# Host-side layout of the per-head, per-pair and expert weights, and the DRAM spill and reload of x1 by chunk

A Trainium2 kernel in raw Bass, reviewed for correctness before it was run.

## The reference

~~~python
import numpy as np
import jax
import jax.numpy as jnp
def _softmax(x, axis=-1):
    return jax.nn.softmax(x, axis=axis)
def _gelu(x):
    return jax.nn.gelu(x, approximate=True)
def _silu(x):
    return jax.nn.silu(x)
def _sigmoid(x):
    return jax.nn.sigmoid(x)
def _layernorm(x, axis=-1, eps=1e-05):
    m = jnp.mean(x, axis=axis, keepdims=True)
    v = jnp.var(x, axis=axis, keepdims=True)
    return (x - m) / jnp.sqrt(v + eps)
def _scatter_add(tgt, idx, src, axis=0):
    return tgt.at[idx].add(src)
def _segment_sum(src, seg, n):
    return jax.ops.segment_sum(src, seg, n)
kernel_name = 'mk_seq_postln_d1_jaxref_r8_73ab13'
def setup_inputs(seed: int=0):
    np.random.seed(seed)
    _w = jnp.asarray
    def _L0_attn_setup():
        import jax, jax.numpy as jnp
        import numpy as np
        HIDDEN = 256
        KEY = 256
        EPS = 1e-05
        key = jax.random.key(seed)
        k1, k2, k3 = jax.random.split(key, 3)
        B, S = (4, 256)
        x = jax.random.normal(k1, (B, S, HIDDEN), dtype=jnp.float32)
        bq = 1.0 / np.sqrt(HIDDEN)
        qkv = jax.random.uniform(k2, (HIDDEN, KEY * 3), minval=-bq, maxval=bq, dtype=jnp.float32)
        bo = 1.0 / np.sqrt(KEY)
        o_proj = jax.random.uniform(k3, (KEY, HIDDEN), minval=-bo, maxval=bo, dtype=jnp.float32)
        gamma = jnp.ones((HIDDEN,), dtype=jnp.float32)
        beta = jnp.zeros((HIDDEN,), dtype=jnp.float32)
        return {'x': x, 'qkv': qkv, 'o_proj': o_proj, 'gamma': gamma, 'beta': beta}
    _L0_attn_in = _L0_attn_setup()
    def _L0_ffn_setup():
        import jax, jax.numpy as jnp
        import numpy as np
        import math
        B, S, D = (2, 256, 256)
        H, HD = (16, 128)
        E, I = (4, 256)
        TOP_K = 2
        ROPE_THETA = 10000.0
        def _layernorm(x, w, b):
            mu = jnp.mean(x, axis=-1, keepdims=True)
            var = jnp.mean(jnp.square(x - mu), axis=-1, keepdims=True)
            return (x - mu) * jax.lax.rsqrt(var + 1e-05) * w + b
        def _rotate_half(x):
            x1, x2 = jnp.split(x, 2, axis=-1)
            return jnp.concatenate((-x2, x1), axis=-1)
        def _attention(h, wq, bq, wk, bk, wv, bv, wo, bo):
            b, s, _ = h.shape
            q = (h @ wq + bq).reshape(b, s, H, HD).transpose(0, 2, 1, 3)
            k = (h @ wk + bk).reshape(b, s, H, HD).transpose(0, 2, 1, 3)
            v = (h @ wv + bv).reshape(b, s, H, HD).transpose(0, 2, 1, 3)
            inv_freq = 1.0 / ROPE_THETA ** (jnp.arange(0, HD, 2, dtype=jnp.float32) / HD)
            freqs = jnp.arange(s, dtype=jnp.float32)[:, None] * inv_freq[None, :]
            emb = jnp.concatenate((freqs, freqs), axis=-1)
            cos = jnp.cos(emb)[None, None]
            sin = jnp.sin(emb)[None, None]
            q = q * cos + _rotate_half(q) * sin
            k = k * cos + _rotate_half(k) * sin
            scores = jnp.einsum('bhqd,bhkd->bhqk', q, k) / math.sqrt(HD)
            causal = jnp.tril(jnp.ones((s, s), bool))
            scores = jnp.where(causal[None, None], scores, jnp.finfo(jnp.float32).min)
            probs = jax.nn.softmax(scores.astype(jnp.float32), axis=-1).astype(q.dtype)
            out = jnp.einsum('bhqk,bhkd->bhqd', probs, v)
            out = out.transpose(0, 2, 1, 3).reshape(b, s, H * HD)
            return out @ wo + bo
        def _moe(h, w_gate, we1, be1, we2, be2):
            b, s, d = h.shape
            x = h.reshape(-1, d)
            t = x.shape[0]
            raw = jax.nn.softmax(x @ w_gate, axis=-1)
            top_vals, top_idx = jax.lax.top_k(raw, TOP_K)
            w = jax.nn.softmax(top_vals, axis=-1)
            comb = jnp.zeros((t, E), x.dtype).at[jnp.arange(t)[:, None], top_idx].add(w)
            hmid = jax.nn.gelu(jnp.einsum('td,edi->tei', x, we1) + be1[None], approximate=False)
            eout = jnp.einsum('tei,eid->ted', hmid, we2) + be2[None]
            out = jnp.einsum('te,ted->td', comb, eout)
            return out.reshape(b, s, d)
        key = jax.random.key(seed)
        ks = jax.random.split(key, 20)
        s = 0.02
        p = {'hidden_states': jax.random.normal(ks[0], (B, S, D), jnp.float32), 'wq': jax.random.normal(ks[1], (D, H * HD), jnp.float32) * s, 'bq': jnp.zeros((H * HD,), jnp.float32), 'wk': jax.random.normal(ks[2], (D, H * HD), jnp.float32) * s, 'bk': jnp.zeros((H * HD,), jnp.float32), 'wv': jax.random.normal(ks[3], (D, H * HD), jnp.float32) * s, 'bv': jnp.zeros((H * HD,), jnp.float32), 'wo': jax.random.normal(ks[4], (H * HD, D), jnp.float32) * s, 'bo': jnp.zeros((D,), jnp.float32), 'ln1_w': jnp.ones((D,), jnp.float32), 'ln1_b': jnp.zeros((D,), jnp.float32), 'ln2_w': jnp.ones((D,), jnp.float32), 'ln2_b': jnp.zeros((D,), jnp.float32), 'w_gate': jax.random.normal(ks[5], (D, E), jnp.float32) * s, 'we1': jax.random.normal(ks[6], (E, D, I), jnp.float32) * s, 'be1': jnp.zeros((E, I), jnp.float32), 'we2': jax.random.normal(ks[7], (E, I, D), jnp.float32) * s, 'be2': jnp.zeros((E, D), jnp.float32)}
        return p
    _L0_ffn_in = _L0_ffn_setup()
    _d = {'L0_attn_x': _L0_attn_in['x'], 'L0_attn_qkv': _L0_attn_in['qkv'], 'L0_attn_o_proj': _L0_attn_in['o_proj'], 'L0_attn_gamma': _L0_attn_in['gamma'], 'L0_attn_beta': _L0_attn_in['beta'], 'L0_ffn_wq': _L0_ffn_in['wq'], 'L0_ffn_bq': _L0_ffn_in['bq'], 'L0_ffn_wk': _L0_ffn_in['wk'], 'L0_ffn_bk': _L0_ffn_in['bk'], 'L0_ffn_wv': _L0_ffn_in['wv'], 'L0_ffn_bv': _L0_ffn_in['bv'], 'L0_ffn_wo': _L0_ffn_in['wo'], 'L0_ffn_bo': _L0_ffn_in['bo'], 'L0_ffn_ln1_w': _L0_ffn_in['ln1_w'], 'L0_ffn_ln1_b': _L0_ffn_in['ln1_b'], 'L0_ffn_ln2_w': _L0_ffn_in['ln2_w'], 'L0_ffn_ln2_b': _L0_ffn_in['ln2_b'], 'L0_ffn_w_gate': _L0_ffn_in['w_gate'], 'L0_ffn_we1': _L0_ffn_in['we1'], 'L0_ffn_be1': _L0_ffn_in['be1'], 'L0_ffn_we2': _L0_ffn_in['we2'], 'L0_ffn_be2': _L0_ffn_in['be2']}
    _x0 = _d['L0_attn_x']
    _d['L0_attn_x'] = jax.random.normal(jax.random.fold_in(jax.random.key(seed), 1), (2, 1024, 256), dtype=_x0.dtype)
    del _x0
    return _d
def reference(L0_attn_x, L0_attn_qkv, L0_attn_o_proj, L0_attn_gamma, L0_attn_beta, L0_ffn_wq, L0_ffn_bq, L0_ffn_wk, L0_ffn_bk, L0_ffn_wv, L0_ffn_bv, L0_ffn_wo, L0_ffn_bo, L0_ffn_ln1_w, L0_ffn_ln1_b, L0_ffn_ln2_w, L0_ffn_ln2_b, L0_ffn_w_gate, L0_ffn_we1, L0_ffn_be1, L0_ffn_we2, L0_ffn_be2):
    def _L0_attn_ref(x, qkv, o_proj, gamma, beta):
        import jax, jax.numpy as jnp
        import numpy as np
        HIDDEN = 256
        KEY = 256
        EPS = 1e-05
        residual = x
        mu = jnp.mean(x, axis=-1, keepdims=True)
        var = jnp.mean((x - mu) ** 2, axis=-1, keepdims=True)
        x_norm = (x - mu) / jnp.sqrt(var + EPS) * gamma + beta
        q = x_norm @ qkv[:, :KEY]
        k = x_norm @ qkv[:, KEY:2 * KEY]
        v = x_norm @ qkv[:, 2 * KEY:]
        scale = 1.0 / jnp.sqrt(jnp.float32(KEY))
        scores = jnp.einsum('bsk,btk->bst', q, k) * scale
        S_len = x.shape[1]
        causal = jnp.tril(jnp.ones((S_len, S_len), dtype=bool))
        scores = jnp.where(causal[None], scores, -jnp.inf)
        attn = jax.nn.softmax(scores, axis=-1)
        out = attn @ v
        out = out @ o_proj
        return out + residual
    def _L0_ffn_ref(hidden_states, wq, bq, wk, bk, wv, bv, wo, bo, ln1_w, ln1_b, ln2_w, ln2_b, w_gate, we1, be1, we2, be2):
        import jax, jax.numpy as jnp
        import numpy as np
        import math
        B, S, D = (2, 256, 256)
        H, HD = (16, 128)
        E, I = (4, 256)
        TOP_K = 2
        ROPE_THETA = 10000.0
        def _layernorm(x, w, b):
            mu = jnp.mean(x, axis=-1, keepdims=True)
            var = jnp.mean(jnp.square(x - mu), axis=-1, keepdims=True)
            return (x - mu) * jax.lax.rsqrt(var + 1e-05) * w + b
        def _rotate_half(x):
            x1, x2 = jnp.split(x, 2, axis=-1)
            return jnp.concatenate((-x2, x1), axis=-1)
        def _attention(h, wq, bq, wk, bk, wv, bv, wo, bo):
            b, s, _ = h.shape
            q = (h @ wq + bq).reshape(b, s, H, HD).transpose(0, 2, 1, 3)
            k = (h @ wk + bk).reshape(b, s, H, HD).transpose(0, 2, 1, 3)
            v = (h @ wv + bv).reshape(b, s, H, HD).transpose(0, 2, 1, 3)
            inv_freq = 1.0 / ROPE_THETA ** (jnp.arange(0, HD, 2, dtype=jnp.float32) / HD)
            freqs = jnp.arange(s, dtype=jnp.float32)[:, None] * inv_freq[None, :]
            emb = jnp.concatenate((freqs, freqs), axis=-1)
            cos = jnp.cos(emb)[None, None]
            sin = jnp.sin(emb)[None, None]
            q = q * cos + _rotate_half(q) * sin
            k = k * cos + _rotate_half(k) * sin
            scores = jnp.einsum('bhqd,bhkd->bhqk', q, k) / math.sqrt(HD)
            causal = jnp.tril(jnp.ones((s, s), bool))
            scores = jnp.where(causal[None, None], scores, jnp.finfo(jnp.float32).min)
            probs = jax.nn.softmax(scores.astype(jnp.float32), axis=-1).astype(q.dtype)
            out = jnp.einsum('bhqk,bhkd->bhqd', probs, v)
            out = out.transpose(0, 2, 1, 3).reshape(b, s, H * HD)
            return out @ wo + bo
        def _moe(h, w_gate, we1, be1, we2, be2):
            b, s, d = h.shape
            x = h.reshape(-1, d)
            t = x.shape[0]
            raw = jax.nn.softmax(x @ w_gate, axis=-1)
            top_vals, top_idx = jax.lax.top_k(raw, TOP_K)
            w = jax.nn.softmax(top_vals, axis=-1)
            comb = jnp.zeros((t, E), x.dtype).at[jnp.arange(t)[:, None], top_idx].add(w)
            hmid = jax.nn.gelu(jnp.einsum('td,edi->tei', x, we1) + be1[None], approximate=False)
            eout = jnp.einsum('tei,eid->ted', hmid, we2) + be2[None]
            out = jnp.einsum('te,ted->td', comb, eout)
            return out.reshape(b, s, d)
        a = _attention(_layernorm(hidden_states, ln1_w, ln1_b), wq, bq, wk, bk, wv, bv, wo, bo)
        h = hidden_states + a
        m = _moe(_layernorm(h, ln2_w, ln2_b), w_gate, we1, be1, we2, be2)
        return h + m
    x = L0_attn_x
    x = _layernorm(x + _L0_attn_ref(x, L0_attn_qkv, L0_attn_o_proj, L0_attn_gamma, L0_attn_beta), axis=-1)
    x = _layernorm(x + _L0_ffn_ref(x, L0_ffn_wq, L0_ffn_bq, L0_ffn_wk, L0_ffn_bk, L0_ffn_wv, L0_ffn_bv, L0_ffn_wo, L0_ffn_bo, L0_ffn_ln1_w, L0_ffn_ln1_b, L0_ffn_ln2_w, L0_ffn_ln2_b, L0_ffn_w_gate, L0_ffn_we1, L0_ffn_be1, L0_ffn_we2, L0_ffn_be2), axis=-1)
    return x
_drawn_inputs = setup_inputs
def setup_inputs(seed=0):
    import zlib
    import numpy as np
    out = dict(_drawn_inputs(seed))
    spreads = {'L0_attn_gamma': (1.0, 0.6),
     'L0_attn_beta': (0.0, 0.542),
     'L0_ffn_bq': (0.0, 0.8),
     'L0_ffn_bk': (0.0, 0.8),
     'L0_ffn_bv': (0.0, 0.1),
     'L0_ffn_bo': (0.0, 0.1),
     'L0_ffn_ln1_w': (1.0, 0.6),
     'L0_ffn_ln1_b': (0.0, 0.531),
     'L0_ffn_ln2_w': (1.0, 0.6),
     'L0_ffn_ln2_b': (0.0, 0.8),
     'L0_ffn_be1': (0.0, 0.8),
     'L0_ffn_be2': (0.0, 0.284)}
    factors = {'L0_ffn_wq': 8.0, 'L0_ffn_wk': 8.0, 'L0_ffn_wv': 2.768, 'L0_ffn_we1': 2.771}
    for name, (base, spread) in spreads.items():
        noise = np.random.default_rng([zlib.crc32(name.encode()), seed]).standard_normal(out[name].shape)
        drawn = base * np.exp(spread * noise) if base else spread * noise
        out[name] = jnp.asarray(drawn.astype(out[name].dtype))
    for name, factor in factors.items():
        out[name] = (out[name] * factor).astype(out[name].dtype)
    return out
~~~

## The kernel before

This version passed the check below.

Parts that the change does not touch are left out, as marked.

~~~python
from contextlib import ExitStack
import numpy as np
import concourse.bass as bass
from concourse import mybir
F32 = mybir.dt.float32
F32R = mybir.dt.float32r
BF16 = mybir.dt.bfloat16
ALU = mybir.AluOpType
ACT = mybir.ActivationFunctionType
AX = mybir.AxisListType
P = 128
BATCH, T, D = 2, 1024, 256
NT = T // P
KD = D // P
HEADS, HD = 16, 128
PAIRS = HEADS // 2
EXPERTS, INNER = 4, 256
EPS = 1e-5
CH = 512
NC = T // CH
TC = CH // P
MASKED = -1e30
ABOVE_ALL = 3e38
S1_SCALE = 1.0 / 16.0
ROOT_SCALE = float(HD ** -0.25)
THETA = 10000.0
UNITS = 2 + BATCH * HEADS
LAST = UNITS - 1
HEAD_UNITS = range(2, UNITS)
# ... lines 30 to 43 left out
VALUES = values_of(LAST) + 1
QK_JC = ((0, 0), (1, 0), (0, 1), (1, 1))
TG = [[i + 1] if i < 4 else [4, i - 3] for i in range(NT)]
LN_VECTORS = (0, 0, 1, 1, 2, 2)
LN_JOBS = 6
END_JOB = 6
LAST_EXPERT = (BATCH - 1, NC * EXPERTS - 1)
SCALED = (3, 2)
TAIL = ((0, 1), (2,), (3,))
VEC_ROWS = 68
class Event:
    def __init__(self, sem, order, step=1):
        self.sem, self.step, self.signalled = sem, step, 0
        self.place = {key: n for n, key in enumerate(order)}
    def at(self, *key):
        return (self.place[key] + 1) * self.step
    def up(self, *key):
        assert self.place[key] == self.signalled, key
        self.signalled += 1
        return self.step
class Steps:
    def __init__(self, sem):
        self.sem, self.n = sem, 0
    def next(self):
        self.n += 1
        return self.n
def build(nc, A):
    with ExitStack() as ctx:
        def sb(name, shape, dt=F32):
            return ctx.enter_context(nc.sbuf_tensor(name, shape, dt))
        def sem(name):
            return ctx.enter_context(nc.semaphore(name))
        def event(name, order, step=1):
            return Event(sem(name), list(order), step)
        spill = nc.dram_tensor("x1_rows", (BATCH, T, D), F32).ap()
        ps_s = ctx.enter_context(nc.psum_tensor("ps_s", [P, 4, CH], F32))
        ps_t = ctx.enter_context(nc.psum_tensor("ps_t", [P, 2, CH], F32))
        ps_m = ctx.enter_context(nc.psum_tensor("ps_m", [P, 2, CH], F32))
        ident = sb("ident", [P, P])
        causal = sb("causal", [P, T], BF16)
        minus_half = sb("minus_half", [P, 2 * TC])
        zero = sb("zero", [P, 1])
        held = sb("held", [P, 1])
        rope = sb("rope", [P, 2, T])
        cos_t, sin_t = rope[:, 0, :], rope[:, 1, :]
        x1_back = rope[:, :, :].rearrange("p a (t d) -> p (a t) d", d=D)
        vec = sb("vec", [P, VEC_ROWS])
        ln_w = vec[:, 0:6].rearrange("p (m k) -> p m k", k=KD)
        ln_b = vec[:, 6:12].rearrange("p (m k) -> p m k", k=KD)
        be1 = vec[:, 12:20].rearrange("p (e i) -> p e i", i=2)
        bv = vec[:, 20:36]
        w_gate = sb("w_gate", [P, KD, EXPERTS])
        bqk = sb("bqk", [P, 2, HEADS])
        bo = sb("bo", [P, D])
        bv_sum = sb("bv_sum", [P, D])
# ... lines 99 to 101 left out
        bob = sb("bob", [P, 1, D])
        hT_hi = sb("hT_hi", [P, BATCH, KD, T], F32R)
        hT_lo = sb("hT_lo", [P, BATCH, KD, T], F32R)
        acc = sb("acc", [P, BATCH, NT, D])
        qk_hi = sb("qk_hi", [P, 2, 2, T], F32R)
        qk_lo = sb("qk_lo", [P, 2, 2, T], F32R)
        v_hi = sb("v_hi", [P, 2, NT, D], F32R)
        v_lo = sb("v_lo", [P, 2, NT, D], F32R)
        pT_hi = sb("pT_hi", [P, NT, CH], F32R)
        pT_lo = sb("pT_lo", [P, NT, CH], F32R)
        oT_hi = sb("oT_hi", [P, CH], F32R)
        oT_lo = sb("oT_lo", [P, CH], F32R)
        prob_s = sb("prob_s", [P, 10 * P])
        prob_b = sb("prob_b", [P, 2, T])
        nothing = prob_b[:, 0, 0:P]
        out_st = prob_b[:, :, :].rearrange("p a (t d) -> p (a t) d", d=D)
        work = sb("work", [P, 7, CH])
        qb, qs, qc = work[:, 0:2, :], work[:, 2:4, :], work[:, 4:7, :]
        gelu = work[:, 0:2, :]
        be2 = work[:, 4:6, :].rearrange("p a (e n) -> p (a e) n", n=D)
        attn_st = work[:, 0:4, :]
        wst = sb("wst", [P, 2, CH])
        wqk_st = wst[:, 0, :].rearrange("p (j k n) -> p j k n", j=2, k=KD)
        wv_st = wst[:, 1, :].rearrange("p (k n) -> p k n", k=KD)
        wo_st = sb("wo_st", [P, D])
        wqk_hi = sb("wqk_hi", [P, 2, 2, KD, HD], F32R)
        wqk_lo = sb("wqk_lo", [P, 2, 2, KD, HD], F32R)
        wv_hi = sb("wv_hi", [P, KD, D], F32R)
        wv_lo = sb("wv_lo", [P, KD, D], F32R)
        wo_hi = sb("wo_hi", [P, 2, D], F32R)
        wo_lo = sb("wo_lo", [P, 2, D], F32R)
        rows = sb("rows", [P, TC, D])
        hf = sb("hf", [P, KD, CH])
        stats = sb("stats", [P, NC, TC, 6])
        mv = sb("mv", [P, NC, TC, 2])
        var = sb("var", [P, NC, 2, TC])
        recip = sb("recip", [P, NC, TC])
        rstd = sb("rstd", [P, NC, 2, TC])
        nmr = sb("nmr", [P, NC, TC])
        nmax = sb("nmax", [P, 2, NT])
        rsum = sb("rsum", [P, 2, NT])
        rinv = sb("rinv", [P, 2, NT])
        logit = sb("logit", [P, NT, EXPERTS])
        prob4 = sb("prob4", [P, NT, EXPERTS])
        beats = sb("beats", [P, NT, EXPERTS, EXPERTS])
        rank = sb("rank", [P, NT, EXPERTS])
        is1 = sb("is1", [P, NT, EXPERTS])
        is2 = sb("is2", [P, NT, EXPERTS])
        g1 = sb("g1", [P, NT, 1])
        g2 = sb("g2", [P, NT, 1])
        g3 = sb("g3", [P, NT, 1])
        g4 = sb("g4", [P, NT, 1])
        e21 = sb("e21", [P, NT, 1])
        comb = sb("comb", [P, BATCH, NT, EXPERTS])
        heads4 = [(u, x) for u in HEAD_UNITS for x in range(4)]
        all4 = [(u, x) for u in range(UNITS) for x in range(4)]
        tiles8 = [(u, i) for u in range(UNITS) for i in range(NT)]
        t_groups = [(u, i, j) for u in range(UNITS) for i in range(NT) for j in range(len(TG[i]))]
        outs2 = [(u, c) for u in HEAD_UNITS for c in range(NC)]
        outs4 = [(u, c, g) for u in HEAD_UNITS for c in range(NC) for g in range(2)]
        first4 = [(u, c, g) for u in range(2) for c in range(NC) for g in range(2)]
        v_groups = [(s, g) for s in range(VALUES) for g in range(4)]
        jobs = [(job, c) for job in range(END_JOB + BATCH) for c in range(NC)][:-1]
        ln_tiles = [(job, c, k) for job in range(LN_JOBS) for c in range(NC) for k in range(KD)]
        later = [key for key in ln_tiles if key[0] >= 1]
        pair_halves = [(p, h) for p in range(PAIRS) for h in range(2)]
        chunks = [(b, c) for b in range(BATCH) for c in range(NC)]
        mids = [(b, n) for b in range(BATCH) for n in range(16)]
        we_pieces = [(m, e) for m in (2, 1) for e in range(EXPERTS)]
        const_done = sem("const_done")
        nothing_done = sem("nothing_done")
        x_ld = {(b, c, g): sem(f"x_ld_{b}{c}{g}") for b, c in chunks for g in range(2)}
        bo_ld = sem("bo_ld")
        w_attn_ld = [sem(f"w_attn_ld_{m}") for m in range(2)]
# ... lines 176 to 189 left out
        ln_links = Steps(sem("ln_links"))
        ln_var = event("ln_var", jobs)
        ln_rstd = event("ln_rstd", jobs)
        ln_nmr = event("ln_nmr", [key for key in jobs if key[0] >= 5])
        ln_x1 = event("ln_x1", [(*key, t) for key in jobs if key[0] in (2, 3) for t in range(TC)])
        rows_dve = event("rows_dve", [(*key, t) for key in jobs if key[0] in (0, 1, 4) for t in range(TC)])
        rows_act = event("rows_act", [(*key, t) for key in jobs if key[0] in (2, 3, 5) for t in range(TC)])
        tail_var = [sem(f"tail_var_{g}") for g in range(len(TAIL))]
        tail_rstd = [sem(f"tail_rstd_{g}") for g in range(len(TAIL))]
        tail_rows_done = [sem(f"tail_rows_done_{g}") for g in range(len(TAIL))]
        rows_end = event("rows_end", [(*key, t) for key in jobs if key[0] >= END_JOB for t in range(TC)])
        ln_mm = event("ln_mm", ln_tiles)
        ln_f = event("ln_f", ln_tiles)
        hT_lo_dve = event("hT_lo_dve", ln_tiles[:4])
        hT_hi_act = event("hT_hi_act", later)
        hT_lo_pool = event("hT_lo_pool", later)
        doubled = event("doubled", chunks)
        spilled = {key: sem(f"spilled_{key[0]}{key[1]}") for key in chunks}
        x1_ld = event("x1_ld", [(b,) for b in range(BATCH)], 16)
        x1_added = event("x1_added", chunks)
        bob_mm = sem("bob_mm")
        bv_links = Steps(sem("bv_links"))
        bv_added = event("bv_added", pair_halves)
        bv_hi_done = sem("bv_hi_done")
        bv_lo_done = sem("bv_lo_done")
        bob_done = sem("bob_done")
        bob_added = event("bob_added", chunks)
        wqk_ld = event("wqk_ld", pair_halves, 32)
        wqk_hi_done = event("wqk_hi_done", pair_halves)
        wqk_lo_done = event("wqk_lo_done", pair_halves)
        wv_ld = event("wv_ld", [(p,) for p in range(PAIRS)], 16)
        wv_hi_done = event("wv_hi_done", [(p,) for p in range(PAIRS)])
        wv_lo_done = event("wv_lo_done", [(p,) for p in range(PAIRS)])
        wo_ld = event("wo_ld", pair_halves, 16)
        wo_hi_done = event("wo_hi_done", pair_halves)
        wo_lo_done = event("wo_lo_done", pair_halves)
        qk_mm = event("qk_mm", all4)
        first_hi = event("first_hi", all4[:8])
        first_lo = event("first_lo", all4[:8])
        qb_done = event("qb_done", heads4)
        swapped = [event(f"swapped_{s}", [(u, x) for u, x in heads4 if x % 2 == s], 32) for s in range(2)]
        sin_done = event("sin_done", heads4)
        cos_done = event("cos_done", heads4)
        rope_done = event("rope_done", heads4)
        qk_hi_done = event("qk_hi_done", heads4)
        qk_lo_done = event("qk_lo_done", heads4)
# ... lines 236 to 247 left out
        o_lo = event("o_lo", outs2)
        rinv_done = event("rinv_done", [(u, c) for u in range(UNITS) for c in range(NC)])
        wo_mm = event("wo_mm", outs4)
        acc_done = event("acc_done", first4 + outs4)
        we_ld = [event(f"we_ld_{s}", [(m, e) for m, e in we_pieces if e % 2 == s], 16) for s in range(2)]
        we_hi = event("we_hi", we_pieces)
        we_lo = event("we_lo", we_pieces)
        gate_mm = event("gate_mm", chunks)
        gate_got = event("gate_got", chunks)
        gate_links = Steps(sem("gate_links"))
        gate_in = event("gate_in", [(b, n) for b in range(BATCH) for n in range(2)])
        gate_exp = event("gate_exp", [(b, n) for b in range(BATCH) for n in range(2)])
        gated = event("gated", [(b,) for b in range(BATCH)])
        mid_mm = event("mid_mm", mids)
        gelu_done = event("gelu_done", mids)
# ... lines 263 to 273 left out
        tail_stored = sem("tail_stored")
        stored = [event(f"stored_{c}", [(b,) for b in range(BATCH)], 32) for c in range(NC)]
        def flat(x):
            return x.rearrange("p a n -> p (a n)")
        def rows_event(job):
# ... lines 279 to 302 left out
        def t_bank(u, i, j):
            return ps_t[:, t_mm.place[u, i, j] % 2, :]
        def tiles_of(c):
            return slice(TC * c, TC * (c + 1))
        scaled = prob_s[:, 0:T]
# ... lines 308 to 312 left out
        def we1_part(n, e, k):
            return flat((qk_hi, qk_lo)[n][:, 0])[:, (2 * e + k) * INNER:(2 * e + k + 1) * INNER]
        def we2_part(n, e, k):
            return (v_hi, v_lo)[n][:, 0, 2 * e + k, :]
# ... lines 317 to 335 left out
        def _(pe):
            freed = {"gate": gate_got, "pv": o_lo, "pvs": acc_done, "wo": acc_done, "mid": gelu_done}
            def take_bank(*use):
                n = len(shared)
                if n >= 2:
                    kind, *key = list(shared)[n - 2]
                    if kind == "q":
                        empty = first_lo if key[0] < 2 else cos_done
                    elif kind == "v":
                        empty = v_lo_done
                    elif kind == "ln":
                        empty = hT_hi_act
                    elif kind == "fold":
                        empty = None
                        pe.wait_ge(fold_lo[key[0]], 1)
                    elif kind == "bob":
                        empty = None
# ... lines 353 to 355 left out
                    if empty:
                        pe.wait_ge(empty.sem, empty.at(*key))
                shared[use] = n
                return ps_m[:, n % 2, :]
            def product(out, lhs, rhs, first, last):
                for k, (x, y) in enumerate(((0, 0), (0, 1), (1, 0))):
                    ins = pe.matmul(out, lhs[x], rhs[y], start=first and k == 0, stop=last and k == 2)
                return ins
# ... lines 364 to 463 left out
            def scores(u, i):
# ... lines 465 to 475 left out
                pieces = score_bank(u, i)
                for first, key, width in pieces:
                    out = all_scores[:, first:first + width]
                    keys = slice(key, key + width)
                    if u < 2:
                        for j in range(KD):
# ... lines 482 to 487 left out
            def transposes(u, i):
                pe.wait_ge(exp_done.sem, exp_done.at(u, i))
                for j, size in enumerate(TG[i]):
                    m = t_mm.place[u, i, j]
                    if m >= 2:
# ... lines 493 to 511 left out
            def outputs(u, c):
# ... lines 513 to 517 left out
                for j in range(tiles):
# ... lines 519 to 521 left out
                    slot = j + (4 if c == 0 else 0)
                    vals = slice(h * HD, (h + 1) * HD)
                    last = product(out[:, off:CH], (v_hi[:, s, j, vals], v_lo[:, s, j, vals]),
                                   (pT_hi[:, slot, off:CH], pT_lo[:, slot, off:CH]), j == 0, j == tiles - 1)
# ... lines 526 to 543 left out
            def gate_logits(b, c):
# ... lines 545 to 548 left out
                for t in range(TC):
                    for k in range(KD):
                        last = pe.matmul(out[:, t * EXPERTS:(t + 1) * EXPERTS], hf[:, k, t * P:(t + 1) * P],
                                         w_gate[:, k, :], start=(k == 0), stop=(k == KD - 1))
                last.then_inc(gate_mm.sem, gate_mm.up(b, c))
            def expert_in(b, u):
                c, e = u // EXPERTS, u % EXPERTS
                if e == 0:
                    await_hT(4 + b, c)
# ... lines 558 to 566 left out
            def expert_out(b, u):
                e = u % EXPERTS
                if b == 0 and u < EXPERTS:
                    pe.wait_ge(we_lo.sem, we_lo.at(2, e))
                if (b, u) != LAST_EXPERT:
# ... lines 572 to 859 left out
        def _(act):
# ... lines 861 to 866 left out
            def high_bias_row():
                act.wait_ge(bv_added.sem, bv_added.at(PAIRS - 1, 1))
                act.activation(bv_hi[:, :], bv_sum[:, :], ACT.Copy).then_inc(bv_hi_done, 1)
            def high_fold(m):
# ... lines 871 to 977 left out
            def high_qk_weights(p, h):
                act.wait_ge(wqk_ld.sem, wqk_ld.at(p, h))
                if p:
                    act.wait_ge(qk_mm.sem, qk_mm.at(unit_of(p - 1, 1, h), 3))
                act.activation(wqk_hi[:, h].rearrange("p j k n -> p (j k n)"), wst[:, 0, :], ACT.Copy,
                               scale=ROOT_SCALE).then_inc(wqk_hi_done.sem, wqk_hi_done.up(p, h))
            def high_v_weights(p):
                act.wait_ge(wv_ld.sem, wv_ld.at(p))
                act.wait_ge(v_mm.sem, v_mm.at(2 * p + 1, 3))
                act.activation(flat(wv_hi[:, :, :]), wst[:, 1, :],
# ... lines 988 to 1017 left out
            def high_expert(m, e):
                act.wait_ge(we_ld[e % 2].sem, we_ld[e % 2].at(m, e))
                if e == 0:
                    if m == 2:
                        act.wait_ge(pv_mm.sem, pv_mm.at(LAST - 2, 1))
                    else:
                        act.wait_ge(s_mm.sem, s_mm.at(LAST - 1, NT - 1))
                act.activation(we_dst(m, e, 0), wst[:, e % 2, :], ACT.Copy).then_inc(we_hi.sem, we_hi.up(m, e))
            def gelu_mid(b, n):
                act.wait_ge(mid_mm.sem, mid_mm.at(b, n))
# ... lines 1028 to 1031 left out
                act.activation(gelu[:, n % 2, :], m_bank("mid", b, n), ACT.Gelu,
                               bias=be1[:, n // 2 % EXPERTS, n % 2:n % 2 + 1]).then_inc(gelu_done.sem, gelu_done.up(b, n))
            def high_mid(b, n):
                u = n // 2
# ... lines 1036 to 1372 left out
        def _(dve):
# ... lines 1374 to 1376 left out
            def low_fold(m):
                dve.wait_ge(fold_hi[m], 1)
                hi, lo = (wo_hi, wo_lo) if m == 3 else (wv_hi, wv_lo)
                dve.scalar_tensor_tensor(flat(lo[:, :, :]), m_bank("fold", m), S1_SCALE if m == 3 else 1.0,
                                         flat(hi[:, :, :]).bitcast(F32), ALU.mult, ALU.subtract).then_inc(fold_lo[m], 1)
            def half_stats(g):
                dve.wait_ge(x_ld[0, 0, g], 16)
# ... lines 1384 to 1559 left out
            def invert(u, c):
                dve.wait_ge(exp_done.sem, exp_done.at(u, TC * c + TC - 1))
                dve.reciprocal(rinv[:, u % 2, tiles_of(c)], rsum[:, u % 2, tiles_of(c)]).then_inc(
                    rinv_done.sem, rinv_done.up(u, c))
            def accumulate(u, c, g):
# ... lines 1565 to 1571 left out
                else:
                    before = same_rows_before(u)
                    if before is None:
                        dve.wait_ge(ln_x1.sem, ln_x1.at(2 + b, c, 2 * g + 1))
                        dve.wait_ge(spilled[b, c], 16)
                    else:
                        dve.wait_ge(acc_done.sem, acc_done.at(before, c, g))
# ... lines 1579 to 1585 left out
            def gate_copy(b, c):
                dve.wait_ge(gate_mm.sem, gate_mm.at(b, c))
                dve.tensor_copy(logit[:, tiles_of(c), :], m_bank("gate", b, c)[:, 0:TC * EXPERTS].rearrange(
                    "p (t e) -> p t e", e=EXPERTS)).then_inc(gate_got.sem, gate_got.up(b, c))
            def gating_1(b):
                wide = [P, NT, EXPERTS]
# ... lines 1592 to 1595 left out
            def gating_2(b):
# ... lines 1597 to 1601 left out
                for a in range(EXPERTS):
# ... lines 1603 to 1605 left out
                    if a + 1 < EXPERTS:
                        last = dve.tensor_tensor(beats[:, :, a + 1:, a],
                                                 prob4[:, :, a:a + 1].to_broadcast([P, NT, EXPERTS - 1 - a]),
                                                 prob4[:, :, a + 1:], ALU.is_ge)
                link(last, gate_links)
# ... lines 1611 to 1618 left out
            def gating_3(b):
                wide = [P, NT, EXPERTS]
                dve.wait_ge(gate_exp.sem, gate_exp.at(b, 1))
                link(dve.tensor_scalar(g2[:, :, :], e21[:, :, :], 1.0, None, ALU.add), gate_links)
# ... lines 1623 to 1627 left out
            def mix_tile(t):
                b, (c, e) = LAST_EXPERT[0], (NC - 1, EXPERTS - 1)
                if t == 2:
                    dve.wait_ge(tile_mm, 1)
# ... lines 1632 to 1636 left out
                tile = TC * c + t
                ins = dve.scalar_tensor_tensor(acc[:, b, tile, :], out,
                                               comb[:, b, tile, e:e + 1], acc[:, b, tile, :], ALU.mult, ALU.add)
                if t == 2:
                    ins.then_inc(tile_mixed, 1)
                else:
                    ins.then_inc(mixed.sem, mixed.up(b, 15))
            def mix(b, u, g):
                c, e, n = u // EXPERTS, u % EXPERTS, 2 * u + g
                bank = ps_s[:, n % 4, :]
                dve.wait_ge(out_mm.sem, out_mm.at(b, n))
                if (b, c) != (BATCH - 1, NC - 1) or e not in SCALED:
                    if n == 0 and b == 0:
                        dve.wait_ge(be2_ld, 16)
                    halves = bank.rearrange("p (t d) -> p t d", d=D)
                    link(dve.tensor_tensor(halves, halves, be2[:, e:e + 1, :].to_broadcast([P, 2, D]), ALU.add), mix_links)
                if e == 0:
                    dve.wait_ge(gated.sem, gated.at(b))
                    dve.wait_ge(x1_added.sem, x1_added.at(b, c))
                    if c and b:
                        dve.wait_ge(bias_added.sem, bias_added.at(SCALED[-1]))
                else:
                    dve.wait_ge(mixed.sem, mixed.at(b, n - 2))
                for t in range(2):
                    tile = TC * c + 2 * g + t
                    last = dve.scalar_tensor_tensor(acc[:, b, tile, :], bank[:, t * D:(t + 1) * D],
                                                    comb[:, b, tile, e:e + 1], acc[:, b, tile, :], ALU.mult, ALU.add)
                last.then_inc(mixed.sem, mixed.up(b, n))
            def start():
# ... lines 1666 to 1985 left out
        def _(pool):
# ... lines 1987 to 2001 left out
            def ln_power(job, c):
# ... lines 2003 to 2008 left out
                n = 2 if job in (2, 3) else 1
                pool.tensor_tensor(flat(rstd[:, c, 0:n, :]), flat(var[:, c, 0:n, :]), minus_half[:, 0:n * TC],
                                   ALU.pow).then_inc(ln_rstd.sem, ln_rstd.up(job, c))
            def half_power(g):
# ... lines 2013 to 2034 left out
            def low_v_weights(p):
                pool.wait_ge(wv_hi_done.sem, wv_hi_done.at(p))
                pool.tensor_tensor(flat(wv_lo[:, :, :]), wst[:, 1, :], flat(wv_hi[:, :, :]).bitcast(F32),
                                   ALU.subtract).then_inc(wv_lo_done.sem, wv_lo_done.up(p))
            def low_o_weights(p, h):
# ... lines 2040 to 2055 left out
                cols = slice(c * CH, (c + 1) * CH)
                pool.wait_ge(qk_hi_done.sem, qk_hi_done.at(u, x))
                pool.tensor_tensor(qk_lo[:, u % 2, j, cols], qc[:, ring3(u, x), :], qk_hi[:, u % 2, j, cols].bitcast(F32),
                                   ALU.subtract).then_inc(qk_lo_done.sem, qk_lo_done.up(u, x))
            def low_expert(m, e):
                pool.wait_ge(we_hi.sem, we_hi.at(m, e))
                pool.tensor_tensor(we_dst(m, e, 1), wst[:, e % 2, :], we_dst(m, e, 0).bitcast(F32),
                                   ALU.subtract).then_inc(we_lo.sem, we_lo.up(m, e))
            def add_row(b, c):
                if b == 0 and c == 0:
                    pool.wait_ge(bob_done, 1)
                pool.wait_ge(acc_done.sem, acc_done.at(unit_of(PAIRS - 1, b, 1), c, 1))
                x = acc[:, b, tiles_of(c), :]
                pool.tensor_tensor(x, x, bob[:, :, :].to_broadcast([P, TC, D]),
                                   ALU.add).then_inc(bob_added.sem, bob_added.up(b, c))
            def add_x1(b, c):
                ready = rows_event(4 + b)
                pool.wait_ge(ready.sem, ready.at(4 + b, c, TC - 1))
                pool.wait_ge(x1_ld.sem, x1_ld.at(b))
                if (b, c) == (0, 0):
                    pool.wait_ge(gate_in.sem, gate_in.at(0, 1))
                x = flat(acc[:, b, tiles_of(c), :])
                pool.tensor_tensor(x, x, flat(x1_back[:, tiles_of(c), :]),
                                   ALU.add).then_inc(x1_added.sem, x1_added.up(b, c))
            def add_scaled(e):
                b, c = LAST_EXPERT[0], NC - 1
                pool.wait_ge(bias_scaled.sem, bias_scaled.at(e))
                if e == SCALED[0]:
                    pool.wait_ge(x1_added.sem, x1_added.at(b, c))
                else:
                    pool.wait_ge(bias_added.sem, bias_added.at(SCALED[0]))
                x = flat(acc[:, b, tiles_of(c), :])
                pool.tensor_tensor(x, x, scaled, ALU.add).then_inc(bias_added.sem, bias_added.up(e))
            def low_mid(b, n):
                pool.wait_ge(mid_hi_done.sem, mid_hi_done.at(b, n))
                u = n // 2
                pool.tensor_tensor(mid_part(1, u, n % 2), gelu[:, n % 2, :], mid_part(0, u, n % 2).bitcast(F32),
# ... lines 2093 to 2241 left out
            ends()
        @block.sync
        def _(sp):
            def load_x(b, c):
                for g in range(2):
                    part = slice(TC * c + 2 * g, TC * c + 2 * g + 2)
                    sp.dma_start(acc[:, b, part, :], A["x_tiles"][b, c, :, 2 * g:2 * g + 2, :]).then_inc(x_ld[b, c, g], 16)
            def load_half(g):
                part = slice(2 * g, 2 * g + 2)
                sp.dma_start(acc[:, 0, part, :], A["x_tiles"][0, 0, :, part, :]).then_inc(x_ld[0, 0, g], 16)
            def load_first():
                sp.dma_start(attn_st[:, 0:2, :], A["attn_w"][:, 0:2, :]).then_inc(w_attn_ld[0], 16)
            def load_rest():
                sp.dma_start(attn_st[:, 2:4, :], A["attn_w"][:, 2:4, :]).then_inc(w_attn_ld[1], 16)
            def load_rope():
                for dst, src in ((cos_t, A["rope_cos"]), (sin_t, A["rope_sin"])):
                    sp.dma_start(dst, src).then_inc(rope_ld, 16)
            def load_qk_weights(p, h):
                cols = slice((2 * p + h) * HD, (2 * p + h + 1) * HD)
                if (p, h) != (0, 0):
                    sp.wait_ge(wqk_lo_done.sem, wqk_lo_done.place[p, h])
                for j, name in enumerate(("wq", "wk")):
                    sp.dma_start(wqk_st[:, j], A["L0_ffn_" + name][:, cols].rearrange("(k p) n -> p k n", p=P)).then_inc(wqk_ld.sem, 16)
                wqk_ld.up(p, h)
            def load_v_weights(p):
                cols = slice(2 * p * HD, 2 * (p + 1) * HD)
                if p:
                    sp.wait_ge(wv_lo_done.sem, p)
                sp.dma_start(wv_st, A["L0_ffn_wv"][:, cols].rearrange("(k p) n -> p k n", p=P)).then_inc(wv_ld.sem, wv_ld.up(p))
            def load_o_weights(p, h):
                n = wo_ld.place[p, h]
                if n:
                    sp.wait_ge(wo_lo_done.sem, n)
                    sp.wait_ge(bv_added.sem, n)
                sp.dma_start(wo_st[:, :], A["L0_ffn_wo"][(2 * p + h) * HD:(2 * p + h + 1) * HD, :]).then_inc(wo_ld.sem, wo_ld.up(p, h))
            def swap(u, x):
                sp.wait_ge(qb_done.sem, qb_done.at(u, x))
                before = q_before(u, x, 2)
                if before:
                    sp.wait_ge(rope_done.sem, rope_done.at(*before))
                half = HD // 2
                sp.dma_start(qs[0:half, x % 2, :], qb[half:HD, x % 2, :]).then_inc(swap_of(u, x).sem, 16)
                sp.dma_start(qs[half:HD, x % 2, :], qb[0:half, x % 2, :]).then_inc(swap_of(u, x).sem, 16)
                swap_of(u, x).up(u, x)
            def dram_rows(x, b, c):
                return x[b].rearrange("(t p) d -> p t d", p=P)[:, tiles_of(c), :]
            def keep_x1(b, c):
                sp.wait_ge(ln_x1.sem, ln_x1.at(2 + b, c, TC - 1))
                sp.dma_start(dram_rows(spill, b, c), acc[:, b, tiles_of(c), :]).then_inc(spilled[b, c], 16)
            def load_x1(b):
                for c in range(NC):
                    sp.wait_ge(spilled[b, c], 16)
                if b == 0:
                    sp.wait_ge(rope_done.sem, rope_done.at(LAST, 3))
                else:
                    sp.wait_ge(x1_added.sem, x1_added.at(0, 1))
                sp.dma_start(x1_back, spill[b].rearrange("(t p) d -> p t d", p=P)).then_inc(x1_ld.sem, x1_ld.up(b))
            def load_expert(m, e):
                n = we_hi.place[m, e]
                if n >= 2:
                    sp.wait_ge(we_lo.sem, n - 1)
                else:
                    sp.wait_ge(wqk_lo_done.sem, wqk_lo_done.at(PAIRS - 1, 1))
                    sp.wait_ge(wv_lo_done.sem, wv_lo_done.at(PAIRS - 1))
                src = A["L0_ffn_we1" if m == 1 else "L0_ffn_we2"][e].rearrange("(k p) n -> p k n", p=P)
                sp.dma_start(wst[:, e % 2, :].rearrange("p (k n) -> p k n", k=KD), src).then_inc(we_ld[e % 2].sem, we_ld[e % 2].up(m, e))
            def load_be2():
                sp.wait_ge(qk_lo_done.sem, qk_lo_done.at(LAST, 3))
                sp.dma_start(flat(be2), A["L0_ffn_be2"].rearrange("e n -> (e n)").partition_broadcast(P)).then_inc(be2_ld, 16)
            def store(b, c):
                for g in range(2):
                    sp.wait_ge(rows_end.sem, rows_end.at(END_JOB + b, c, 2 * g + 1))
                    sp.dma_start(dram_rows(A["out"], b, c)[:, 2 * g:2 * g + 2, :],
                                 out_st[:, TC * c + 2 * g:TC * c + 2 * g + 2, :]).then_inc(stored[c].sem, 16)
                stored[c].up(b)
            def store_tail(g):
                b, c = LAST_EXPERT[0], NC - 1
                first, end = TAIL[g][0], TAIL[g][-1] + 1
                sp.wait_ge(tail_rows_done[g], 1)
                sp.dma_start(dram_rows(A["out"], b, c)[:, first:end, :],
                             out_st[:, TC * c + first:TC * c + end, :]).then_inc(tail_stored, 16)
            def finish():
                sp.wait_ge(stored[0].sem, stored[0].at(1))
                sp.wait_ge(stored[1].sem, stored[1].at(0))
                sp.wait_ge(tail_stored, 16 * len(TAIL))
            def load_vectors():
                sp.dma_start(bo[:, :], A["L0_ffn_bo"].partition_broadcast(P)).then_inc(bo_ld, 16)
                for k in range(KD):
                    sp.dma_start(w_gate[:, k, :], A["L0_ffn_w_gate"][k * P:(k + 1) * P, :]).then_inc(moe_ld, 16)
            def start():
                load_half(0)
# ... lines 2333 to 2359 left out
            def head(u):
                n, p, r = u + 1, pair_of(u), (u - 2) % 4
                swap(n, 0)
                if r == 0 and p + 1 < PAIRS:
                    load_qk_weights(p + 1, 0)
                    load_v_weights(p + 1)
# ... lines 2366 to 2371 left out
                if r == 3:
                    load_o_weights(p + 1, 1)
            def ends():
                swap(LAST - 1, 0)
                load_expert(2, 0)
                swap(LAST - 1, 1)
                load_expert(2, 1)
                swap(LAST - 1, 2)
                swap(LAST - 1, 3)
                swap(LAST, 0)
                load_expert(2, 3)
                load_expert(2, 2)
                swap(LAST, 1)
                swap(LAST, 2)
                swap(LAST, 3)
                load_expert(1, 0)
                load_expert(1, 1)
                load_expert(1, 2)
                load_x1(0)
                load_x1(1)
                load_expert(1, 3)
                load_be2()
                store(0, 0)
                store(0, 1)
                store(1, 0)
                store_tail(1)
                store_tail(0)
                store_tail(2)
                finish()
            start()
            for u in range(3, LAST - 2):
                head(u)
            ends()
_INS = ["L0_ffn_wq", "L0_ffn_wk", "L0_ffn_wv", "L0_ffn_wo", "L0_ffn_bo", "L0_ffn_w_gate", "L0_ffn_we1", "L0_ffn_we2",
        "L0_ffn_be2"]
_COLUMNS = ["L0_attn_gamma", "L0_ffn_ln1_w", "L0_ffn_ln2_w", "L0_attn_beta", "L0_ffn_ln1_b", "L0_ffn_ln2_b",
            "L0_ffn_be1", "L0_ffn_bv", "L0_ffn_bq", "L0_ffn_bk"]
def _by_partition(rows):
    return np.asarray(rows).reshape(-1, P, rows.shape[-1]).transpose(1, 0, 2)
def _laid_out(inputs):
    q, k, v = (np.asarray(inputs["L0_attn_qkv"])[:, m * D:(m + 1) * D].T for m in range(3))
    tiles = [_by_partition(w) for w in (q, k, v, inputs["L0_attn_o_proj"])]
    return {
        "x_tiles": np.asarray(inputs["L0_attn_x"]).reshape(BATCH, NC, TC, P, D).transpose(0, 1, 3, 2, 4),
        "attn_w": np.stack(tiles, axis=1).reshape(P, 4, KD * D),
        "vectors": np.concatenate([np.asarray(inputs[n]).reshape(-1, P) for n in _COLUMNS]).T,
    }
def _rope_tables():
    inv = (np.float32(1.0) / np.float32(THETA) ** (np.arange(0, HD, 2, dtype=np.float32) / np.float32(HD))).astype(np.float32)
    angle = np.concatenate([inv, inv])[:, None] * np.arange(T, dtype=np.float32)[None, :]
    sign = np.where(np.arange(HD) < HD // 2, -1.0, 1.0).astype(np.float32)[:, None]
    return np.cos(angle).astype(np.float32), (np.sin(angle) * sign).astype(np.float32)
def kernel(**inputs):
    import concourse.bacc as bacc
    from concourse.bass_utils import run_bass_kernel_spmd
    nc = bacc.Bacc("TRN2", target_bir_lowering=False, num_devices=1, dynamic_dma_scratch_size=1024)
    arrays, dram = {}, {}
    cos, sin = _rope_tables()
    for name, a in [(n, inputs[n]) for n in _INS] + [*_laid_out(inputs).items(), ("rope_cos", cos), ("rope_sin", sin)]:
        a = np.ascontiguousarray(a)
        arrays[f"in_{name}"] = a
        dram[name] = nc.dram_tensor(f"in_{name}", a.shape, mybir.dt.from_np(a.dtype), kind="ExternalInput").ap()
    dram["out"] = nc.dram_tensor("out_rows", (BATCH, T, D), F32, kind="ExternalOutput").ap()
# ... lines 2435 to 2438 left out
~~~

## The change

The change makes the weight and spill DMAs contiguous. Query and key weights, value weights and expert weights are rearranged on the host into partition-major blocks, so each staging load is one DMA of 2 KiB per partition and the query/key pair needs one DMA instead of two. The x1 rows are spilled to DRAM in the same partition-major form. They come back one chunk of four tiles at a time, each chunk with its own semaphore, so the second batch's first chunk can be fetched as soon as the first batch's first chunk has been added.

~~~diff
--- before.py
+++ after.py
@@ -74,9 +74,9 @@
         def sem(name):
             return ctx.enter_context(nc.semaphore(name))
         def event(name, order, step=1):
             return Event(sem(name), list(order), step)
-        spill = nc.dram_tensor("x1_rows", (BATCH, T, D), F32).ap()
+        spill = nc.dram_tensor("x1_rows", (BATCH, NC, P, TC * D), F32).ap()
         ps_s = ctx.enter_context(nc.psum_tensor("ps_s", [P, 4, CH], F32))
         ps_t = ctx.enter_context(nc.psum_tensor("ps_t", [P, 2, CH], F32))
         ps_m = ctx.enter_context(nc.psum_tensor("ps_m", [P, 2, CH], F32))
         ident = sb("ident", [P, P])
@@ -121,9 +121,8 @@
         be2 = work[:, 4:6, :].rearrange("p a (e n) -> p (a e) n", n=D)
         attn_st = work[:, 0:4, :]
         wst = sb("wst", [P, 2, CH])
         wqk_st = wst[:, 0, :].rearrange("p (j k n) -> p j k n", j=2, k=KD)
-        wv_st = wst[:, 1, :].rearrange("p (k n) -> p k n", k=KD)
         wo_st = sb("wo_st", [P, D])
         wqk_hi = sb("wqk_hi", [P, 2, 2, KD, HD], F32R)
         wqk_lo = sb("wqk_lo", [P, 2, 2, KD, HD], F32R)
         wv_hi = sb("wv_hi", [P, KD, D], F32R)
@@ -204,18 +203,18 @@
         hT_hi_act = event("hT_hi_act", later)
         hT_lo_pool = event("hT_lo_pool", later)
         doubled = event("doubled", chunks)
         spilled = {key: sem(f"spilled_{key[0]}{key[1]}") for key in chunks}
-        x1_ld = event("x1_ld", [(b,) for b in range(BATCH)], 16)
+        x1_ld = {key: sem(f"x1_ld_{key[0]}{key[1]}") for key in chunks}
         x1_added = event("x1_added", chunks)
         bob_mm = sem("bob_mm")
         bv_links = Steps(sem("bv_links"))
         bv_added = event("bv_added", pair_halves)
         bv_hi_done = sem("bv_hi_done")
         bv_lo_done = sem("bv_lo_done")
         bob_done = sem("bob_done")
         bob_added = event("bob_added", chunks)
-        wqk_ld = event("wqk_ld", pair_halves, 32)
+        wqk_ld = event("wqk_ld", pair_halves, 16)
         wqk_hi_done = event("wqk_hi_done", pair_halves)
         wqk_lo_done = event("wqk_lo_done", pair_halves)
         wv_ld = event("wv_ld", [(p,) for p in range(PAIRS)], 16)
         wv_hi_done = event("wv_hi_done", [(p,) for p in range(PAIRS)])
@@ -2070,9 +2069,9 @@
                                    ALU.add).then_inc(bob_added.sem, bob_added.up(b, c))
             def add_x1(b, c):
                 ready = rows_event(4 + b)
                 pool.wait_ge(ready.sem, ready.at(4 + b, c, TC - 1))
-                pool.wait_ge(x1_ld.sem, x1_ld.at(b))
+                pool.wait_ge(x1_ld[b, c], 16)
                 if (b, c) == (0, 0):
                     pool.wait_ge(gate_in.sem, gate_in.at(0, 1))
                 x = flat(acc[:, b, tiles_of(c), :])
                 pool.tensor_tensor(x, x, flat(x1_back[:, tiles_of(c), :]),
@@ -2256,19 +2255,15 @@
             def load_rope():
                 for dst, src in ((cos_t, A["rope_cos"]), (sin_t, A["rope_sin"])):
                     sp.dma_start(dst, src).then_inc(rope_ld, 16)
             def load_qk_weights(p, h):
-                cols = slice((2 * p + h) * HD, (2 * p + h + 1) * HD)
                 if (p, h) != (0, 0):
                     sp.wait_ge(wqk_lo_done.sem, wqk_lo_done.place[p, h])
-                for j, name in enumerate(("wq", "wk")):
-                    sp.dma_start(wqk_st[:, j], A["L0_ffn_" + name][:, cols].rearrange("(k p) n -> p k n", p=P)).then_inc(wqk_ld.sem, 16)
-                wqk_ld.up(p, h)
+                sp.dma_start(wst[:, 0, :], A["head_qk"][2 * p + h]).then_inc(wqk_ld.sem, wqk_ld.up(p, h))
             def load_v_weights(p):
-                cols = slice(2 * p * HD, 2 * (p + 1) * HD)
                 if p:
                     sp.wait_ge(wv_lo_done.sem, p)
-                sp.dma_start(wv_st, A["L0_ffn_wv"][:, cols].rearrange("(k p) n -> p k n", p=P)).then_inc(wv_ld.sem, wv_ld.up(p))
+                sp.dma_start(wst[:, 1, :], A["pair_v"][p]).then_inc(wv_ld.sem, wv_ld.up(p))
             def load_o_weights(p, h):
                 n = wo_ld.place[p, h]
                 if n:
                     sp.wait_ge(wo_lo_done.sem, n)
@@ -2286,26 +2281,25 @@
             def dram_rows(x, b, c):
                 return x[b].rearrange("(t p) d -> p t d", p=P)[:, tiles_of(c), :]
             def keep_x1(b, c):
                 sp.wait_ge(ln_x1.sem, ln_x1.at(2 + b, c, TC - 1))
-                sp.dma_start(dram_rows(spill, b, c), acc[:, b, tiles_of(c), :]).then_inc(spilled[b, c], 16)
-            def load_x1(b):
-                for c in range(NC):
-                    sp.wait_ge(spilled[b, c], 16)
+                sp.dma_start(spill[b, c], flat(acc[:, b, tiles_of(c), :])).then_inc(spilled[b, c], 16)
+            def load_x1(b, c):
+                sp.wait_ge(spilled[b, c], 16)
                 if b == 0:
                     sp.wait_ge(rope_done.sem, rope_done.at(LAST, 3))
                 else:
-                    sp.wait_ge(x1_added.sem, x1_added.at(0, 1))
-                sp.dma_start(x1_back, spill[b].rearrange("(t p) d -> p t d", p=P)).then_inc(x1_ld.sem, x1_ld.up(b))
+                    sp.wait_ge(x1_added.sem, x1_added.at(0, c))
+                sp.dma_start(flat(x1_back[:, tiles_of(c), :]), spill[b, c]).then_inc(x1_ld[b, c], 16)
             def load_expert(m, e):
                 n = we_hi.place[m, e]
                 if n >= 2:
                     sp.wait_ge(we_lo.sem, n - 1)
                 else:
                     sp.wait_ge(wqk_lo_done.sem, wqk_lo_done.at(PAIRS - 1, 1))
                     sp.wait_ge(wv_lo_done.sem, wv_lo_done.at(PAIRS - 1))
-                src = A["L0_ffn_we1" if m == 1 else "L0_ffn_we2"][e].rearrange("(k p) n -> p k n", p=P)
-                sp.dma_start(wst[:, e % 2, :].rearrange("p (k n) -> p k n", k=KD), src).then_inc(we_ld[e % 2].sem, we_ld[e % 2].up(m, e))
+                sp.dma_start(wst[:, e % 2, :], A["expert_1" if m == 1 else "expert_2"][e]).then_inc(
+                    we_ld[e % 2].sem, we_ld[e % 2].up(m, e))
             def load_be2():
                 sp.wait_ge(qk_lo_done.sem, qk_lo_done.at(LAST, 3))
                 sp.dma_start(flat(be2), A["L0_ffn_be2"].rearrange("e n -> (e n)").partition_broadcast(P)).then_inc(be2_ld, 16)
             def store(b, c):
@@ -2386,10 +2380,12 @@
                 swap(LAST, 3)
                 load_expert(1, 0)
                 load_expert(1, 1)
                 load_expert(1, 2)
-                load_x1(0)
-                load_x1(1)
+                load_x1(0, 0)
+                load_x1(0, 1)
+                load_x1(1, 0)
+                load_x1(1, 1)
                 load_expert(1, 3)
                 load_be2()
                 store(0, 0)
                 store(0, 1)
@@ -2401,18 +2397,24 @@
             start()
             for u in range(3, LAST - 2):
                 head(u)
             ends()
-_INS = ["L0_ffn_wq", "L0_ffn_wk", "L0_ffn_wv", "L0_ffn_wo", "L0_ffn_bo", "L0_ffn_w_gate", "L0_ffn_we1", "L0_ffn_we2",
-        "L0_ffn_be2"]
+_INS = ["L0_ffn_wo", "L0_ffn_bo", "L0_ffn_w_gate", "L0_ffn_be2"]
 _COLUMNS = ["L0_attn_gamma", "L0_ffn_ln1_w", "L0_ffn_ln2_w", "L0_attn_beta", "L0_ffn_ln1_b", "L0_ffn_ln2_b",
             "L0_ffn_be1", "L0_ffn_bv", "L0_ffn_bq", "L0_ffn_bk"]
 def _by_partition(rows):
     return np.asarray(rows).reshape(-1, P, rows.shape[-1]).transpose(1, 0, 2)
 def _laid_out(inputs):
     q, k, v = (np.asarray(inputs["L0_attn_qkv"])[:, m * D:(m + 1) * D].T for m in range(3))
     tiles = [_by_partition(w) for w in (q, k, v, inputs["L0_attn_o_proj"])]
+    wq, wk = (np.asarray(inputs[n]).reshape(KD, P, HEADS, HD) for n in ("L0_ffn_wq", "L0_ffn_wk"))
+    wv = np.asarray(inputs["L0_ffn_wv"]).reshape(KD, P, PAIRS, 2 * HD)
+    experts = [np.asarray(inputs[n]).reshape(EXPERTS, KD, P, D) for n in ("L0_ffn_we1", "L0_ffn_we2")]
     return {
+        "head_qk": np.stack([wq, wk]).transpose(3, 2, 0, 1, 4).reshape(HEADS, P, 2 * KD * HD),
+        "pair_v": wv.transpose(2, 1, 0, 3).reshape(PAIRS, P, KD * 2 * HD),
+        "expert_1": experts[0].transpose(0, 2, 1, 3).reshape(EXPERTS, P, KD * D),
+        "expert_2": experts[1].transpose(0, 2, 1, 3).reshape(EXPERTS, P, KD * D),
         "x_tiles": np.asarray(inputs["L0_attn_x"]).reshape(BATCH, NC, TC, P, D).transpose(0, 1, 3, 2, 4),
         "attn_w": np.stack(tiles, axis=1).reshape(P, 4, KD * D),
         "vectors": np.concatenate([np.asarray(inputs[n]).reshape(-1, P) for n in _COLUMNS]).T,
     }
~~~

## The check

The check is the build for the chip, then a run in the instruction-level simulator with its race detector on. The run must end, and the outputs must be finite and agree with the reference within bounds. The ways it can end:

A. it passes
B. a data race: two accesses to the same memory (SBUF, PSUM or DRAM) that nothing orders, a PSUM bank conflict among them
C. a semaphore race: a wait that different increments can meet, or an increment or clear that is not ordered with a wait and can change what the wait sees
D. deadlock or hang: instructions wait on each other for ever, whether the build finds the cycle, the simulator stops, or the run times out
E. NaN or inf turns up in an output or on the way
F. wrong values: finite, but they differ from the reference by more than the check allows
G. a read of memory that was never written or still holds another tile's data, or an access out of bounds
H. the build refuses the kernel: no space, an operand or instruction that the hardware rules do not allow, or a check of the builder such as low-precision accumulation
I. the chip stops the program with an error

## The review, before the run

**x1 reload into the rope tables (most at risk).** `x1_back` views `rope` as eight tiles of 256 columns. `tiles_of(0)` is therefore exactly `cos_t`, and `tiles_of(1)` is exactly `sin_t`.
- Both loads for batch 0 wait `rope_done.at(LAST, 3)`, the same guard that covered the whole region before.
- `load_x1(1, c)` now waits `x1_added.at(0, c)` instead of `x1_added.at(0, 1)`. It overwrites only `tiles_of(c)`, and the only visible reader of those bytes is `add_x1(0, c)`, whose completion is that increment.
- The write-after-write against `load_x1(0, c)` is ordered: `x1_ld[0, c]` reaches 16, Pool adds, `x1_added` rises, then SP issues the next load.
- `x1_added` is raised only by Pool in `chunks` order, so the values 1 and 2 identify (0,0) and (0,1).

**x1_ld semaphores.** There are four, each with one DMA adding 16 and one `pool.wait_ge(x1_ld[b, c], 16)`. No wait can be met by another transfer's partial increments, even with two loads in flight. A leftover `x1_ld.sem` in the omitted lines would break the build, but `add_x1` is the natural sole consumer.

**DRAM spill.** `keep_x1` writes `spill[b, c]` and adds 16 to `spilled[b, c]`; `load_x1(b, c)` waits for that same semaphore. Both sides use `[P, TC * D]` with index `t * D + d`, so the layout round-trips. `accumulate` still waits `spilled[b, c]` before changing `acc`.

**Deadlock.** SP issues both batch-0 loads before it waits on any `x1_added`. `add_x1(0, 0)` and `add_x1(0, 1)` therefore depend on nothing queued behind those waits. `load_expert(1, 3)` still follows a wait for `x1_added.at(0, 1)`, as it did before, so no new edge appears.

**Query/key load count.** There are 16 loads. Each formerly added 2×16 with step 32; each now adds 16 with step 16. The only visible wait uses `wqk_ld.at(p, h)` and follows the new step. A load waits `wqk_lo_done.place[p, h]`, meaning every earlier block has been split, so only one DMA on this semaphore is in flight and the staging slot is free.

**Layouts.**
- `head_qk`: the stack is (2, KD, P, HEADS, HD), and transpose (3,2,0,1,4) gives (HEADS, P, j, k, n). Flat position `j*256 + k*128 + n` matches the old `wqk_st` view, with wq at j=0. Head `2 * p + h` selects the same columns as before.
- `pair_v`: (KD, P, PAIRS, 256) becomes (PAIRS, P, k, n), or `k*256 + n`, the old `wv_st` order.
- `expert_1` and `expert_2`: (E, KD, P, 256) becomes (E, P, k, n), the old `(k p) n -> p k n`. INNER and D are both 256, so one reshape serves both.

**Shapes and dtypes.** Each weight load is [128, 512] on both sides, and each x1 transfer is [128, 1024]; all are fp32. The 4 KiB rows have a precedent in the `attn_w` loads. `flat` of these `acc` and `x1_back` slices already exists in Pool code.

**Names.** `_INS` drops wq, wk, wv, we1 and we2, and every visible load of them is replaced. `wv_st` is removed, while `high_v_weights` and `low_v_weights` read `wst[:, 1, :]` directly. `dram_rows` remains for the stores.

**Resources.** Three semaphores are added. Counting the visible declarations and allowing for the omitted ones gives about 130 to 150, below the 256 per NeuronCore that the Trainium skill's overview page states. SBUF and PSUM allocations do not change.

**Expert slots, numerics, PSUM.** `load_expert` keeps its waits and its per-slot semaphores. No arithmetic or matmul flag is touched.

The place that deserves the least trust is the relaxed wait in `load_x1(1, c)`. It is safe as long as no omitted line reads `x1_back` across chunks.

Chances: A 93%, B 2%, C 1%, D 1%, E 0.5%, F 1%, G 0.5%, H 1%, I 0%.

Forecast: A.

## The result

The version passed the check.

## An earlier try

An earlier version of this change failed with a semaphore race:

~~~text
SemaphoreRace: Pool (I-16707) waits for semaphore $156 x1_ld >= 16, which can be met by SP (I-17481) (incremented it to 16) and also by SP (I-17484) (incremented it to 32): on hardware the wait may pass after either.
~~~

From that version to this one:

~~~diff
--- before.py
+++ after.py
@@ -198,19 +198,19 @@
         tail_rows_done = [sem(f"tail_rows_done_{g}") for g in range(len(TAIL))]
         rows_end = event("rows_end", [(*key, t) for key in jobs if key[0] >= END_JOB for t in range(TC)])
         ln_mm = event("ln_mm", ln_tiles)
         ln_f = event("ln_f", ln_tiles)
         hT_lo_dve = event("hT_lo_dve", ln_tiles[:4])
         hT_hi_act = event("hT_hi_act", later)
         hT_lo_pool = event("hT_lo_pool", later)
         doubled = event("doubled", chunks)
         spilled = {key: sem(f"spilled_{key[0]}{key[1]}") for key in chunks}
-        x1_ld = event("x1_ld", chunks, 16)
+        x1_ld = {key: sem(f"x1_ld_{key[0]}{key[1]}") for key in chunks}
         x1_added = event("x1_added", chunks)
         bob_mm = sem("bob_mm")
         bv_links = Steps(sem("bv_links"))
         bv_added = event("bv_added", pair_halves)
         bv_hi_done = sem("bv_hi_done")
         bv_lo_done = sem("bv_lo_done")
         bob_done = sem("bob_done")
         bob_added = event("bob_added", chunks)
         wqk_ld = event("wqk_ld", pair_halves, 16)
@@ -2064,19 +2064,19 @@
                 if b == 0 and c == 0:
                     pool.wait_ge(bob_done, 1)
                 pool.wait_ge(acc_done.sem, acc_done.at(unit_of(PAIRS - 1, b, 1), c, 1))
                 x = acc[:, b, tiles_of(c), :]
                 pool.tensor_tensor(x, x, bob[:, :, :].to_broadcast([P, TC, D]),
                                    ALU.add).then_inc(bob_added.sem, bob_added.up(b, c))
             def add_x1(b, c):
                 ready = rows_event(4 + b)
                 pool.wait_ge(ready.sem, ready.at(4 + b, c, TC - 1))
-                pool.wait_ge(x1_ld.sem, x1_ld.at(b, c))
+                pool.wait_ge(x1_ld[b, c], 16)
                 if (b, c) == (0, 0):
                     pool.wait_ge(gate_in.sem, gate_in.at(0, 1))
                 x = flat(acc[:, b, tiles_of(c), :])
                 pool.tensor_tensor(x, x, flat(x1_back[:, tiles_of(c), :]),
                                    ALU.add).then_inc(x1_added.sem, x1_added.up(b, c))
             def add_scaled(e):
                 b, c = LAST_EXPERT[0], NC - 1
                 pool.wait_ge(bias_scaled.sem, bias_scaled.at(e))
                 if e == SCALED[0]:
@@ -2283,19 +2283,19 @@
             def keep_x1(b, c):
                 sp.wait_ge(ln_x1.sem, ln_x1.at(2 + b, c, TC - 1))
                 sp.dma_start(spill[b, c], flat(acc[:, b, tiles_of(c), :])).then_inc(spilled[b, c], 16)
             def load_x1(b, c):
                 sp.wait_ge(spilled[b, c], 16)
                 if b == 0:
                     sp.wait_ge(rope_done.sem, rope_done.at(LAST, 3))
                 else:
                     sp.wait_ge(x1_added.sem, x1_added.at(0, c))
-                sp.dma_start(flat(x1_back[:, tiles_of(c), :]), spill[b, c]).then_inc(x1_ld.sem, x1_ld.up(b, c))
+                sp.dma_start(flat(x1_back[:, tiles_of(c), :]), spill[b, c]).then_inc(x1_ld[b, c], 16)
             def load_expert(m, e):
                 n = we_hi.place[m, e]
                 if n >= 2:
                     sp.wait_ge(we_lo.sem, n - 1)
                 else:
                     sp.wait_ge(wqk_lo_done.sem, wqk_lo_done.at(PAIRS - 1, 1))
                     sp.wait_ge(wv_lo_done.sem, wv_lo_done.at(PAIRS - 1))
                 sp.dma_start(wst[:, e % 2, :], A["expert_1" if m == 1 else "expert_2"][e]).then_inc(
                     we_ld[e % 2].sem, we_ld[e % 2].up(m, e))
~~~

## Which parts matter

Each of these was run through the same check:

- the change without its part at lines 2290 to 2298 (from `sp.dma_start(dram_rows(spill, b, c), acc[:, b, tiles_of(c), :]).then_i`) of the kernel before: was refused by the build ("ValueError: Input dims and shape must have the same length. input_dims = [["t", "p"], ["d"]], input_shape = [2, 128, 1024] /   line 2398, in _: start() /   line 2345, in start: keep_x1(0, 0)")

## Why

**One semaphore per reload, which the earlier try decides.** The earlier try declared `x1_ld = event("x1_ld", chunks, 16)`, and Pool waited for `x1_ld.at(b, c)`. In code order `load_x1(0, 0)` and `load_x1(0, 1)` come next to each other, and nothing on SP between them waits for the first to land. They were the first two adds on that semaphore, taking it to 16 and then 32.

The wait for chunk (0,0) is `(0 + 1) * 16 = 16`. The checker reported that this wait "can be met by SP (I-17481) (incremented it to 16) and also by SP (I-17484) (incremented it to 32)".

The Trainium skill's page "DMA: Bandwidth & Descriptors" gives the hardware reason. A DMA runs on up to 16 engines that finish independently, and the semaphore counts them. A count of 16 on a shared semaphore can therefore mix parts of two transfers. Pool could then add rows that had not arrived.

The version here uses `x1_ld = {key: sem(f"x1_ld_{key[0]}{key[1]}") for key in chunks}`. Each semaphore has one DMA adding 16 and one `pool.wait_ge(x1_ld[b, c], 16)`. Between the two versions shown, only this semaphore's form differs, and the second passes.

The kernel before could share one semaphore. It had one load per batch, and `load_x1(1)` waited for `x1_added.at(0, 1)`, which needs Pool to have consumed the first load. Cutting each load in two lets two loads be in flight at once.

**Reusing `x1_back`.** `load_x1(1, c)` overwrites `tiles_of(c)` after `sp.wait_ge(x1_added.sem, x1_added.at(0, c))`. For c = 0 the wait is 1, and tiles 0 to 3 are free. For c = 1 the wait is 2, and tiles 4 to 7 are free. Pool raises `x1_added` once per chunk, and `Event.up` asserts the order. Waiting for `x1_added.at(0, 0)` in both cases would let the second load write tiles that `add_x1(0, 1)` may still be reading (not run).

**The DRAM round trip.** `keep_x1(b, c)` raises `spilled[b, c]` by 16, and `load_x1(b, c)` waits for that same key. Write and read both use `spill[b, c]` of shape `[P, TC * D]`, so each value returns to its place. The run with the `keep_x1` and `load_x1` part left out was refused at `keep_x1(0, 0)`, with "Input dims and shape must have the same length" and `input_shape = [2, 128, 1024]`. The new `spill` shape and these two functions must change together. That run says nothing about their ordering.

**Query and key loads.** Two DMAs of 16 with step 32 became one DMA of 16 with step 16. `Event.up` returns the event's step and the new load passes it to `then_inc`, so the DMA's increment and the wait's value both follow the declared 16. The next load waits for `wqk_lo_done.place[p, h]`, so only one load is in flight on this shared semaphore.

**Host layouts.** `transpose(3, 2, 0, 1, 4)` gives (head, partition, j, k, n), the order the old `wqk_st` destination had. The other three arrays keep k before n within a partition. Swapping j and k would keep the shape legal and scramble the weights (not run).

**Not settled.** No variant isolates the layouts, the step change or the looser `x1_added` wait. They are shown correct only together, by the pass. No run shown measures whether the contiguous transfers are faster.

## On a chip

The pass does not show the time gained or lost by the new transfers, and no run on a chip is shown. By the Trainium skill's DMA page, only the full count of 16 means that a transfer has landed. The code respects that for the reloads with one semaphore each, so their ordering should carry over, though this is argued from the page and the code rather than measured.

## The review in hindsight

The review forecast A and was right. The deciding step was the paragraph on `x1_ld`: four semaphores, "one DMA adding 16 and one `pool.wait_ge(x1_ld[b, c], 16)`", and then "No wait can be met by another transfer's partial increments, even with two loads in flight." That is the fault which stopped the earlier try, and the review closed it by counting DMAs per semaphore rather than by trusting the names.

It applied the same test to `wqk_ld`, which stays shared. There it used `wqk_lo_done.place[p, h]` to show that only one load is in flight.

Its check that `spill[b, c]` has one layout on both sides fits the run with that part left out, where the build stopped at the old `keep_x1`, which did not fit the new shape.

It named the looser wait in `load_x1(1, c)` as the place deserving least trust. The earlier try had that same line and was stopped over the semaphore, so the semaphore was the more fragile spot. The review's reasoning about both places was sound, and no real flaw follows from the ranking.

## What to carry to other kernels

When one DMA is split into several, count how many can be in flight on each completion semaphore. If a second load on the same semaphore can be issued before the first has landed, a wait for the first one's total can be met in part by the second, so where a wait counts only the first, give each its own semaphore or hold back the second until the first has landed or been consumed. Where a semaphore stays shared and a wait counts only the loads so far, check that the engine issuing the next load first waits until those have landed or been consumed. When a DRAM buffer's shape changes, change its writer and its reader in the same step.
